# A change to a kernel

A Trainium2 kernel in Tile. Each change is traced through the code before it is run; then its result is given, and at the end why.

## The inputs

From the reference program:

~~~python
kernel_name = 'mk_conv_preact_d2_conv_nhwc768_6fa7ff'
def setup_inputs(seed: int = 0):
    np.random.seed(seed)
    _w = jnp.asarray
    def _rec_inputs():
        import jax
        import jax.numpy as jnp
        _gk = jax.random.key(seed)
        x = -0.0005963 + 1.001 * jax.random.normal(jax.random.fold_in(_gk, 1), (4, 32, 32, 768), jnp.float32)
        return x
    x = _rec_inputs()
    def _L0_conv_setup():
        import jax, jax.numpy as jnp
        import numpy as np
        NUM_HEADS = 12
        def _get_rel_pos(size: int, rel_pos: jnp.ndarray) -> jnp.ndarray:
            coords = jnp.arange(size)[:, None] - jnp.arange(size)[None, :] + (size - 1)
            return rel_pos[coords]
        key = jax.random.key(seed)
        ks = jax.random.split(key, 6)
        C = 768
        hd = C // NUM_HEADS
        H = W = 32
        x = jax.random.normal(ks[0], (4, H, W, C), dtype=jnp.float32)
        Wqkv = jax.random.normal(ks[1], (C, 3 * C), dtype=jnp.float32) * 0.02
        Wproj = jax.random.normal(ks[2], (C, C), dtype=jnp.float32) * 0.02
        bproj = jax.random.normal(ks[3], (C,), dtype=jnp.float32) * 0.02
        rel_pos_h = jax.random.normal(ks[4], (2 * H - 1, hd), dtype=jnp.float32) * 0.02
        rel_pos_w = jax.random.normal(ks[5], (2 * W - 1, hd), dtype=jnp.float32) * 0.02
        return {'x': x, 'Wqkv': Wqkv, 'Wproj': Wproj, 'bproj': bproj, 'rel_pos_h': rel_pos_h, 'rel_pos_w': rel_pos_w}
    _L0_conv_all = _L0_conv_setup()
    _L0_conv_in = {k: v for k, v in _L0_conv_all.items() if k in ('Wqkv', 'Wproj', 'bproj', 'rel_pos_h', 'rel_pos_w', )}
    del _L0_conv_all
    def _L1_conv_setup():
        import jax, jax.numpy as jnp
        import numpy as np
        NUM_HEADS = 12
        def _rel_index(size):
            return jnp.arange(size)[:, None] - jnp.arange(size)[None, :] + (size - 1)
        key = jax.random.key(seed)
        ks = jax.random.split(key, 7)
        B, H, W, C = (192, 14, 14, 768)
        d = C // NUM_HEADS
        L = 2 * 14 - 1
        return {'x': jax.random.normal(ks[0], (B, H, W, C), dtype=jnp.float32), 'qkv_w': jax.random.normal(ks[1], (3 * C, C), dtype=jnp.float32) * 0.02, 'qkv_b': jax.random.normal(ks[2], (3 * C,), dtype=jnp.float32) * 0.02, 'proj_w': jax.random.normal(ks[3], (C, C), dtype=jnp.float32) * 0.02, 'proj_b': jax.random.normal(ks[4], (C,), dtype=jnp.float32) * 0.02, 'rel_pos_h': jax.random.normal(ks[5], (L, d), dtype=jnp.float32) * 0.02, 'rel_pos_w': jax.random.normal(ks[6], (L, d), dtype=jnp.float32) * 0.02}
    _L1_conv_all = _L1_conv_setup()
    _L1_conv_in = {k: v for k, v in _L1_conv_all.items() if k in ('qkv_w', 'qkv_b', 'proj_w', 'proj_b', 'rel_pos_h', 'rel_pos_w', )}
    del _L1_conv_all
    return {
        "x": x,
        "L0_conv_Wqkv": _L0_conv_in["Wqkv"],
        "L0_conv_Wproj": _L0_conv_in["Wproj"],
        "L0_conv_bproj": _L0_conv_in["bproj"],
        "L0_conv_rel_pos_h": _L0_conv_in["rel_pos_h"],
        "L0_conv_rel_pos_w": _L0_conv_in["rel_pos_w"],
        "L1_conv_qkv_w": _L1_conv_in["qkv_w"],
        "L1_conv_qkv_b": _L1_conv_in["qkv_b"],
        "L1_conv_proj_w": _L1_conv_in["proj_w"],
        "L1_conv_proj_b": _L1_conv_in["proj_b"],
        "L1_conv_rel_pos_h": _L1_conv_in["rel_pos_h"],
        "L1_conv_rel_pos_w": _L1_conv_in["rel_pos_w"],
    }
~~~

## The kernel

This version passes the check below.

~~~python
from contextlib import ExitStack
import concourse.bass as bass
import concourse.tile as tile
from concourse import mybir
from concourse._compat import with_exitstack
FP = mybir.dt.float32
AF = mybir.ActivationFunctionType
ALU = mybir.AluOpType
ENGINES = {getattr(mybir.EngineType, e) for e in ("PE", "DVE", "Activation", "Pool", "SP")}
P = 128
B, HW, C = 4, 32, 768
S = HW * HW
NH, D = 12, 64
NC = C // P
NT = S // P
NG, GS = 32, C // 32
EPS = 1e-5
SCALE = D ** -0.5
HALF = 512
LAYERS = 2
NP = NH // 2
FULL = 2 * HW - 1
BIG = 3.0e38
NX, NY = 2 * NC, NC + NC // 2
TOP, LOW = slice(0, D), slice(D, P)
@with_exitstack
def attention_blocks(ctx: ExitStack, tc: tile.TileContext, a: dict, out: bass.AP):
    nc = tc.nc
    PSUM = bass.MemoryType.PSUM
    const = ctx.enter_context(tc.tile_pool(name="const", bufs=1))
    wpool = ctx.enter_context(tc.tile_pool(name="weights", bufs=1))
    wopool = ctx.enter_context(tc.tile_pool(name="wo", bufs=2))
    xpool = ctx.enter_context(tc.tile_pool(name="x", bufs=1))
    apool = ctx.enter_context(tc.tile_pool(name="attn", bufs=11))
    qkpool = ctx.enter_context(tc.tile_pool(name="qk", bufs=2))
    vpool = ctx.enter_context(tc.tile_pool(name="v", bufs=3))
    scpool = ctx.enter_context(tc.tile_pool(name="sc", bufs=6))
    tbpool = ctx.enter_context(tc.tile_pool(name="tb", bufs=3))
    ptpool = ctx.enter_context(tc.tile_pool(name="pt", bufs=2))
    relpool = ctx.enter_context(tc.tile_pool(name="rel", bufs=3))
    iopool = ctx.enter_context(tc.tile_pool(name="io", bufs=4))
    small = ctx.enter_context(tc.tile_pool(name="small", bufs=4))
    dram = ctx.enter_context(tc.tile_pool(name="scratch", bufs=1, space=bass.MemoryType.DRAM))
    dram2 = ctx.enter_context(tc.tile_pool(name="scratch2", bufs=2, space=bass.MemoryType.DRAM))
    ps_s = ctx.enter_context(tc.tile_pool(name="ps_s", bufs=2, space=PSUM))
    ps_m = ctx.enter_context(tc.tile_pool(name="ps_m", bufs=2, space=PSUM))
    mid = [dram.tile([C, S], FP, tag=f"mid{b}", name=f"mid{b}") for b in range(B)]
    srcs = [[a["x"][b] for b in range(B)], mid]
    dsts = [mid, [out[b] for b in range(B)]]
    images = [(l, b) for l in range(LAYERS) for b in range(B)]
    NI = len(images)
    NPAIR = NI * NP
    w_of, wo_of = {}, {}
    tiles = [xpool.tile([P, HALF], FP, tag=f"x{k}", name=f"x{k}") for k in range(NX + NY)]
    x_of, y_of = {0: tiles[:NX]}, {0: tiles[NX:]}
    def make_room(im):
        x, y = x_of[im - 1], y_of[im - 1]
        x_of[im] = spare(im - 1) + y[:3]
        y_of[im] = y[3:NC] + x[NC:]
    def spare(im):
        return y_of[im][NC:] + x_of[im][:NC]
    def load_x(im, c, i, to=None):
        l, b = images[im]
        to = x_of[im][i * NC + c] if to is None else to
        nc.sync.dma_start(
            out=to, in_=srcs[l][b][c * P : (c + 1) * P, i * HALF : (i + 1) * HALF]
        )
    def load_w(g, which):
        im, pair = divmod(g, NP)
        if which == 2:
            w = wpool.tile([P, NC, 2 * P], FP, tag="wv", name=f"wv_{g}")
            src = a[f"wv{images[im][0]}"][pair // 2]
        else:
            w = wpool.tile([P, NC, P], FP, tag=f"w{which}", name=f"w_{g}_{which}")
            src = a[f"wqk{images[im][0]}"][pair, which]
        w_of[g, which] = w
        nc.sync.dma_start(out=w, in_=src.rearrange("p (c o) -> p c o", c=NC))
    for c in range(NC):
        for i in range(2):
            load_x(0, c, i)
    for which in range(3):
        load_w(0, which)
    tabs = {}
    def load_table(l):
        tabs[l] = const.tile([P, 2, 2 * HW], FP, tag="tab", name=f"tab{l}")
        nc.gpsimd.memset(tabs[l], 0.0)
        for i, ax in enumerate("hw"):
            src = a[f"rel{ax}{l}"]
            nc.sync.dma_start(out=tabs[l][:, i, FULL - src.shape[1] : FULL], in_=src)
    def scale_table(l):
        tab = tabs[l]
        for i, ax in enumerate("hw"):
            n = a[f"rel{ax}{l}"].shape[1]
            if n < FULL:
                nc.gpsimd.tensor_copy(
                    tab[:, i, : FULL - n],
                    tab[:, i, FULL - n : FULL - n + 1].to_broadcast([P, FULL - n]),
                )
        nc.gpsimd.tensor_scalar(tab, tab, 1.0 / SCALE, None, ALU.mult)
        tabs[l] = tab.rearrange("p a r -> p (a r)")
    load_table(0)
    scale_table(0)
    bo = []
    for l in range(LAYERS):
        t = const.tile([P, NC], FP, tag=f"bo{l}", name=f"bo{l}")
        nc.sync.dma_start(out=t, in_=a[f"bo{l}"])
        bo.append(t)
    bqkv = const.tile([P, 3, NP], FP, tag="bqkv", name="bqkv")
    nc.sync.dma_start(out=bqkv, in_=a["bqkv1"].rearrange("p (k n) -> p k n", k=3))
    mv_of = {
        im: const.tile([P, NC, 2], FP, tag=f"mv{im}", name=f"mv_{im}") for im in range(NI)
    }
    half_stats = {}
    def stats(im, c, i, x):
        if i == 0:
            half_stats[im] = small.tile([P, 2, 6], FP, tag="st", name=f"st_{im}_{c}")
        st = half_stats[im]
        nc.vector.bn_stats(st[:, i, :], x)
        if i == 1:
            nc.vector.bn_aggr(mv_of[im][:, c, :], st.rearrange("p i s -> p (i s)"))
    def norm(im):
        per = dram2.tile([C, 2], FP, tag="per", name=f"per_{im}")
        back = dram2.tile([C, 2], FP, tag="back", name=f"back_{im}")
        g = small.tile([NG, 2, GS, 2], FP, tag="g", bufs=1, name=f"g_{im}")
        st = small.tile([NG, 2, 6], FP, tag="gst", bufs=1, name=f"gst_{im}")
        mv = small.tile([NG, 3, 2], FP, tag="gmv", bufs=1, name=f"gmv_{im}")
        nrm = small.tile([P, NC, 2], FP, tag="nrm", bufs=2, name=f"nrm_{im}")
        queue = nc.sync if im else nc.scalar
        def gather():
            queue.dma_start(out=per.rearrange("(c p) s -> p c s", p=P), in_=mv_of[im])
        def by_group():
            queue.dma_start(out=g[:, 0, :, :], in_=per.rearrange("(g k) s -> g k s", k=GS))
        def groups():
            for k in range(2):
                nc.vector.bn_stats(st[:, k, :], g[:, 0, :, k])
                nc.vector.bn_aggr(mv[:, k, :], st[:, k, :])
            nc.vector.tensor_scalar(mv[:, 2, 0:1], mv[:, 0, 1:2], mv[:, 1, 0:1], EPS, ALU.add, ALU.add)
            nc.scalar.activation(mv[:, 2, 1:2], mv[:, 2, 0:1], AF.Sqrt)
        def inverses():
            nc.vector.reciprocal(mv[:, 2, 0:1], mv[:, 2, 1:2])
            for k, x in enumerate((mv[:, 0, 0:1], mv[:, 2, 0:1])):
                nc.vector.tensor_copy(g[:, 1, :, k], x.to_broadcast([NG, GS]))
            queue.dma_start(out=back.rearrange("(g k) s -> g k s", k=GS), in_=g[:, 1, :, :])
        def spread():
            queue.dma_start(out=nrm, in_=back.rearrange("(c p) s -> p c s", p=P))
        def apply(c, i):
            x = x_of[im][i * NC + c]
            nc.vector.tensor_scalar(
                x, x, nrm[:, c, 0:1], nrm[:, c, 1:2], ALU.subtract, ALU.mult
            )
        return {1: gather, 2: by_group, 4: groups, 5: inverses, 7: spread}, apply
    qk_of, v_of, rel_of, t_of = {}, {}, {}, {}
    def plain(g):
        return g % NP == 0 or g == 1
    def add(to, t, x, bias=None):
        if bias is None:
            nc.vector.tensor_tensor(to, t, x, ALU.add)
        else:
            nc.vector.scalar_tensor_tensor(to, t, bias, x, ALU.add, ALU.add)
    def project_in(g, unit):
        im, pair = divmod(g, NP)
        xs, ys = x_of[im], y_of[im]
        if unit == 0:
            for which in range(2):
                tag = "qk"[which]
                qk_of[g, which] = qkpool.tile([P, S], FP, tag=tag, name=f"{tag}_{g}")
        if plain(g):
            which, i = divmod(unit, 2)
            w, x = w_of[g, which], xs[i * NC : (i + 1) * NC]
        else:
            w, x = (
                (w_of[g, 0], xs[:NC]), (w_of[g, 4], ys[NC:]),
                (w_of[g, 3], xs[NC:]), (w_of[g, 1], ys[:NC]),
            )[unit]
        t = ps_m.tile([P, 2, HALF], FP, tag="m", name=f"pj_{g}_{unit}")
        for c in range(len(x)):
            for a in range(2):
                rows = slice(a * D, (a + 1) * D)
                nc.tensor.matmul(
                    t[:, a, :], lhsT=w[rows, c, :], rhs=x[c][rows, :],
                    start=(c == 0), stop=(c == len(x) - 1),
                )
            if c < len(x) - 1:
                yield True
        q = [
            qk_of[g, 0][:, i * HALF : (i + 1) * HALF].rearrange("p (m a) -> p m a", a=4)
            for i in range(2)
        ]
        k = qk_of[g, 1].rearrange("p (a m) -> p a m", a=4)
        k = [k[:, :, i * P : (i + 1) * P] for i in range(2)]
        u = [t[:, a, :].rearrange("p (m a) -> p m a", a=4) for a in range(2)]
        t = [x.rearrange("p m a -> p a m") for x in u]
        bias = [None, None]
        if images[im][0]:
            bias = [bqkv[:, which, pair : pair + 1] for which in range(2)]
        if plain(g):
            to = k[i]
            if which == 0:
                to, t = q[i], u
            if images[im][0] == 0:
                nc.scalar.copy(to, t[0])
            else:
                nc.scalar.activation(to, t[0], AF.Identity, bias=bias[which])
            add(to, t[1], to)
        elif unit == 0:
            nc.scalar.copy(k[0], t[0])
            add(q[0], u[1], k[0].rearrange("p a m -> p m a"), bias[0])
        elif unit == 1:
            add(k[0], t[0], k[0])
            add(k[0], t[1], k[0])
        elif unit == 2:
            add(k[1], t[0], k[0])
            add(q[1], u[1], k[1].rearrange("p a m -> p m a"), bias[0])
        else:
            add(k[1], t[0], k[1], bias[1])
            add(k[0], t[0], k[0], bias[1])
            nc.vector.tensor_tensor(k[0], k[0], t[1], ALU.subtract)
        if unit in ((0, 1) if plain(g) else (0, 2)):
            (later if g else mid).append(lambda: positions(g, 1 if unit else 0))
        if g + 1 < NPAIR:
            if unit == (1 if plain(g) else 0):
                later.append(lambda: load_w(g + 1, 0))
            if unit == 3:
                early.append(lambda: load_w(g + 1, 1))
        yield True
    def sum_weights(g):
        w = w_of[g, 0], w_of[g, 1]
        w3 = w_of[g, 3] = wpool.tile([P, NC, P], FP, tag="w3", name=f"w_{g}_3")
        w4 = w_of[g, 4] = wpool.tile([P, NC // 2, P], FP, tag="w4", name=f"w_{g}_4")
        def first():
            nc.scalar.copy(w3[TOP], w[1][LOW])
        def second():
            nc.gpsimd.tensor_tensor(w3[TOP], w3[TOP], w[1][TOP], ALU.add)
            nc.gpsimd.tensor_tensor(w3[LOW], w3[TOP], w[0][TOP], ALU.subtract)
            nc.scalar.copy(w4[TOP], w3[LOW, :3])
            nc.scalar.copy(w4[LOW], w3[LOW, 3:])
            nc.gpsimd.tensor_tensor(w3[LOW], w[0][LOW], w3[LOW], ALU.subtract)
            nc.gpsimd.tensor_tensor(w[1][TOP], w[0][TOP], w[1][TOP], ALU.subtract)
        return first, second
    def sum_input(im, n):
        xs, ys = x_of[im], y_of[im]
        def of(c):
            return (xs[c], xs[NC + c], ys[c], ys[NC + c % 3]) if 0 <= c < NC else 4 * [None]
        a, b, y, z = of(n)
        if a is not None:
            nc.scalar.copy(y[LOW], b[TOP])
        a, b, y, z = of(n - 1)
        if a is not None:
            nc.gpsimd.tensor_tensor(y[TOP], b[LOW], y[LOW], ALU.subtract)
        a, b, y, z = of(n - 2)
        if a is not None:
            half = TOP if n - 2 < 3 else LOW
            nc.vector.tensor_tensor(z[half], y[TOP], a[TOP], ALU.add)
            if n - 2 < 3:
                nc.scalar.copy(y[LOW], z[TOP])
        a, b, y, z = of(n - 3)
        if a is not None:
            nc.vector.tensor_tensor(y[LOW], (y if n - 3 < 3 else z)[LOW], a[LOW], ALU.subtract)
        for c in range(3 * n - 18, 3 * n - 15) if n in (6, 7) else ():
            a, b, y, z = of(c)
            (nc.gpsimd if c in (0, 3, 4) else nc.vector).tensor_tensor(
                b[TOP], b[TOP], a[TOP], ALU.subtract
            )
    def project_values(g, i):
        im, pair = divmod(g, NP)
        xs, w = x_of[im], w_of[g, 2]
        if i == 0:
            for h in range(2):
                v_of[g + h] = vpool.tile([P, NT, P], FP, tag="v", name=f"v_{g + h}")
        t = ps_m.tile([P, 2, 2, 2 * P], FP, tag="m", name=f"pv_{g}_{i}")
        for k in range(2):
            at = 2 * (i % 2) + k
            for c in range(NC):
                for a in range(2):
                    rows = slice(a * D, (a + 1) * D)
                    nc.tensor.matmul(
                        t[:, a, k, :],
                        lhsT=xs[i // 2 * NC + c][rows, at * P : (at + 1) * P], rhs=w[rows, c, :],
                        start=(c == 0), stop=(c == NC - 1),
                    )
                if c % 2 and (k, c) != (1, NC - 1):
                    yield True
        for h in range(2):
            to = v_of[g + h][:, 2 * i : 2 * i + 2, :]
            cols = slice(h * P, (h + 1) * P)
            part = v_of[g + h][:, 2 * i + 4 : 2 * i + 6, :] if i < 2 and g else to
            if i < 2 or g == 0:
                nc.scalar.copy(part, t[:, 0, :, cols])
            else:
                nc.vector.tensor_tensor(to, t[:, 0, :, cols], to, ALU.add)
            nc.vector.tensor_tensor(to, t[:, 1, :, cols], part, ALU.add)
        if i == 3 and g + 2 < NPAIR:
            later.append(lambda: load_w(g + 2, 2))
        yield True
    def positions(g, i):
        l = images[g // NP][0]
        q = qk_of[g, 0]
        if i == 0:
            t_of[g] = dram2.tile([S, 2 * P], FP, tag="tdr", name=f"tdr_{g}")
        ps = ps_m.tile([P, 2, 4, P], FP, tag="m", name=f"tp_{g}_{i}")
        for j in range(4):
            for h in range(2):
                rows = slice(h * D, (h + 1) * D)
                at = 4 * i + j
                nc.tensor.matmul(
                    ps[:, h, j, :], lhsT=q[rows, at * P : (at + 1) * P], rhs=tabs[l][rows, :],
                    start=True, stop=True,
                )
        td = t_of[g]
        for k in range(2):
            if g + 1 < NPAIR:
                t = iopool.tile([P, 2, 2, P], FP, tag="res", name=f"t_{g}_{i}_{k}")
            else:
                t = spare(g // NP)[4 + 2 * i + k].rearrange("p (j h r) -> p j h r", j=2, h=2)
            nc.scalar.copy(t, ps[:, :, 2 * k : 2 * k + 2, :].rearrange("p h j r -> p j h r"))
            at = (2 * i + k) * 2 * P
            nc.scalar.dma_start(
                out=td[at : at + 2 * P, :].rearrange("(j p) r -> p j r", p=P),
                in_=t.rearrange("p j h r -> p j (h r)"),
            )
        if i == 1:
            later.append(lambda: diagonals(g))
    def diagonals(g):
        td = t_of[g]
        rel_of[g] = []
        for half in range(2):
            rel = relpool.tile([P, 2, 2, NT // 2, HW], FP, tag="rel", name=f"rel_{g}_{half}")
            rel_of[g].append(rel)
            for h in range(2):
                for ax in range(2):
                    for y in range(4):
                        step = P * 2 * P - (4 if ax == 0 else 0)
                        at = HW * y * 2 * P + h * P + HW - 1 + 2 * HW * ax - (y if ax == 0 else 0)
                        src = bass.AP(
                            td.tensor, td.offset + at + half * (NT // 2) * step,
                            [[2 * P - ax, HW], [step, NT // 2], [1, HW]],
                        )
                        (nc.scalar if h and not g else nc.sync).dma_start(
                            out=rel[32 * y : 32 * y + 32, h, ax, :, :], in_=src
                        )
    sc_of, st_of, tb_of, pt_of, attn_of = {}, {}, {}, {}, {}
    def biases(g, n):
        rel, m = rel_of[g][n // 4], n % 4
        for h in range(2):
            sc = scpool.tile([P, HW, HW], FP, tag="sc", name=f"sc_{g}_{n}_{h}")
            sc_of[g, n, h] = sc
            shape = [P, 4, 8, HW]
            nc.gpsimd.tensor_tensor(
                sc.rearrange("p (a k) (u l) -> p a l (k u)", a=4, l=8),
                rel[:, h, 0, m, :].unsqueeze(1).unsqueeze(2).to_broadcast(shape),
                rel[:, h, 1, m, :].rearrange("p (l a) -> p a l", a=4).unsqueeze(3).to_broadcast(shape),
                ALU.add,
            )
    def scores(g, n):
        q, k = qk_of[g, 0], qk_of[g, 1]
        ps = [ps_s.tile([P, S], FP, tag="s", name=f"s_{g}_{n}_{h}") for h in range(2)]
        for i in range(2):
            cols = slice(i * HALF, (i + 1) * HALF)
            for h in range(2):
                rows = slice(h * D, (h + 1) * D)
                nc.tensor.matmul(
                    ps[h][:, cols], lhsT=q[rows, n * P : (n + 1) * P], rhs=k[rows, cols],
                    start=True, stop=True,
                )
        scale = SCALE if g // NP < B else SCALE * SCALE
        st = small.tile([P, 3, 2], FP, tag="sm", name=f"sm_{g}_{n}")
        st_of[g, n] = st
        for h in range(2):
            sc = sc_of[g, n, h].rearrange("p k j -> p (k j)")
            nc.vector.tensor_tensor_reduce(
                out=sc, in0=ps[h], in1=sc, scale=-scale, scalar=BIG, op0=ALU.add, op1=ALU.min,
                accum_out=st[:, 0, h : h + 1],
            )
            nc.scalar.activation(
                sc, sc, AF.Exp, bias=st[:, 0, h : h + 1], scale=-1.0,
                accum_out=st[:, 1, h : h + 1],
            )
    def divide(g, n):
        st = st_of[g, n]
        nc.vector.reciprocal(st[:, 2, :], st[:, 1, :])
        for h in range(2):
            sc = sc_of[g, n, h].rearrange("p k j -> p (k j)")
            if h == 0:
                nc.gpsimd.tensor_scalar(sc, sc, st[:, 2, h : h + 1], 1.0, ALU.mult, ALU.mult)
            else:
                nc.scalar.activation(sc, sc, AF.Copy, scale=st[:, 2, h : h + 1])
    def turn(g, n):
        quarter, j = divmod(n, 2)
        for h in range(2):
            if j == 0:
                tb_of[h] = tbpool.tile([P, HW, 2, HW], FP, tag="tb", name=f"tb_{g}_{n}_{h}")
            tb = tb_of[h]
            nc.vector.transpose(tb[:, :, j, :], sc_of[g, n, h])
            if j == 1:
                td = dram2.tile([P, S * 2], FP, tag=f"td{h}", name=f"td_{g}_{n}_{h}")
                nc.sync.dma_start(out=td, in_=tb.rearrange("p k n i -> p (k n i)"))
                (behind if quarter % 2 else behind2).append(
                    lambda queue=None, h=h, td=td: read_back(g, quarter, h, td, queue)
                )
    def read_back(g, quarter, h, td, queue=None):
        pt = ptpool.tile([P, 4, NT, 2 * HW], FP, tag=f"pt{h}", name=f"pt_{g}_{quarter}_{h}")
        pt_of[g, quarter, h] = pt
        (queue or nc.sync).dma_start(
            out=pt.rearrange("p r k t -> p r (k t)"),
            in_=td.rearrange("(r j) (a t) -> (j a) r t", r=4, a=4),
        )
    def weigh(g, quarters):
        half, first = divmod(quarters[0], 2)
        if first == 0:
            attn_of[g, half] = apool.tile([P, HALF], FP, tag="attn", name=f"attn_{g}_{half}")
        n = len(quarters)
        av = ps_m.tile([P, S], FP, tag="m", name=f"av_{g}_{quarters[0]}")[:, : n * 2 * P]
        for at, quarter in enumerate(quarters):
            for k in range(NT):
                for h in range(2):
                    rows = slice(h * D, (h + 1) * D)
                    nc.tensor.matmul(
                        av[rows, at * 2 * P : (at + 1) * 2 * P], lhsT=v_of[g][:, k, rows],
                        rhs=pt_of[g, quarter, h][:, :, k, :], start=(k == 0), stop=(k == NT - 1),
                    )
        at = first * 2 * P
        to = attn_of[g, half][:, at : at + n * 2 * P].rearrange("p (q n r i) -> p q r n i", q=n, n=2, r=4)
        av = av.rearrange("p (q r n i) -> p q r n i", q=n, n=2, r=4)
        im, pair = divmod(g, NP)
        if images[im][0] == 0:
            nc.vector.tensor_copy(to, av)
        else:
            for q in range(n):
                nc.vector.tensor_scalar(to[:, q], av[:, q], bqkv[:, 2, pair : pair + 1], None, ALU.add)
    def cuts(im):
        return [0, NC // 2, NC] if im + 1 < NI else [0, NC // 2, NC - 1, NC]
    parts = [
        (im, p, o, i) for im in range(NI) for p in range(2 if im + 1 < NI else 1)
        for o in range(NC) for i in range(2)
    ]
    place = {part: at for at, part in enumerate(parts)}
    part_of, res_of = {}, {}
    fetched = [0, 0]
    def fetch(upto):
        while fetched[0] <= min(upto, len(parts) - 1):
            im, p, o, i = parts[fetched[0]]
            c0, c1 = cuts(im)[p : p + 2]
            if i == 0:
                w = wopool.tile([P, NC // 2, P], FP, tag="wo", name=f"wo_{im}_{p}_{o}")
                nc.sync.dma_start(
                    out=w[:, : c1 - c0, :],
                    in_=a[f"wo{images[im][0]}"][o][:, c0 * P : c1 * P].rearrange(
                        "p (c o) -> p c o", o=P
                    ),
                )
                for c in range(c0, c1):
                    wo_of[im, o, c] = w[:, c - c0, :]
            fetched[0] += 1
        while fetched[1] <= min(upto, len(parts) - 1):
            im, p, o, i = parts[fetched[1]]
            l, b = images[im]
            if (p, o, i) == (0, 0, 0) and im + 1 < NI:
                part_of[im] = dram2.tile([C, S], FP, tag="part", name=f"part_{im}")
            if im + 1 < NI or 2 * o + i < 4:
                res = iopool.tile([P, HALF], FP, tag="res", name=f"res_{im}_{p}_{o}_{i}")
            else:
                res = spare(im)[2 * o + i - 4]
            res_of[im, p, o, i] = res
            src = srcs[l][b] if p == 0 else part_of[im]
            nc.sync.dma_start(out=res, in_=src[o * P : (o + 1) * P, i * HALF : (i + 1) * HALF])
            fetched[1] += 1
    def fetch_last():
        l = images[NI - 1][0]
        src = a[f"wo{l}"].rearrange("o p (c k) -> c p o k", c=NC)
        for c in range(NC // 2, NC):
            w = wpool.tile([P, NC, P], FP, tag=("w0", "w1", "w3")[c - 3], name=f"w_last_{c}")
            nc.sync.dma_start(out=w, in_=src[c])
            for o in range(NC):
                wo_of[NI - 1, o, c] = w[:, o, :]
    def project_out(im, p, o, i):
        l, b = images[im]
        end = im + 1 == NI
        rows = slice(o * P, (o + 1) * P)
        cols = slice(i * HALF, (i + 1) * HALF)
        c0, c1 = cuts(im)[p : p + 2]
        t = ps_m.tile([P, S], FP, tag="m", name=f"o_{im}_{p}_{o}_{i}")[:, :HALF]
        for c in range(c0, c1):
            nc.tensor.matmul(
                t, lhsT=wo_of[im, o, c], rhs=attn_of[im * NP + c, i],
                start=(c == c0), stop=(c == c1 - 1),
            )
            if c < c1 - 1:
                yield True
        to = res_of[im, 0 if end else p, o, i]
        if p == 0:
            res = res_of[im, p, o, i]
            nc.vector.scalar_tensor_tensor(to, t, bo[l][:, o : o + 1], res, ALU.add, ALU.add)
        else:
            nc.vector.tensor_tensor(to, t, to, ALU.add)
        if p == 1 and l + 1 < LAYERS:
            stats(im + B, o, i, to)
        dst = (part_of[im] if p == 0 and not end else dsts[l][b])[rows, cols]
        if not end:
            early.append(lambda: nc.sync.dma_start(out=dst, in_=to))
        elif p == 2:
            nc.sync.dma_start(out=dst, in_=to)
        if i == 1 and (im, p, o, i) in place:
            if end and o > 1:
                fetch(place[im, p, o, i] + 4)
        yield True
    early, mid, later, behind, behind2 = [], [], [], [], []
    def run(todo):
        while todo:
            todo.pop(0)()
    def prepare(g):
        todo = [
            (project_in(g, unit), NC // 2 if unit == 1 and not plain(g) else NC)
            for unit in range(4) if g < NPAIR
        ]
        if g % 2:
            return todo + [(project_values(g - 1, i), NC) for i in (2, 3)]
        return todo + [(project_values(g, i), NC) for i in (0, 1) if g < NPAIR]
    def put_out(im, p, groups):
        c0, c1 = cuts(im)[p : p + 2]
        return [(project_out(im, p, at // 2, at % 2), c1 - c0) for at in groups]
    def take(groups, n):
        while groups and n > 0:
            group, count = groups[0]
            if next(group, None) is None:
                groups.pop(0)
            else:
                groups[0] = (group, count - 1)
                n -= 1
        while groups and groups[0][1] == 0:
            for _ in groups.pop(0)[0]:
                pass
    with tc.manual_schedule(engines=ENGINES):
        for c in range(NC):
            for i in range(2):
                stats(0, c, i, x_of[0][i * NC + c])
        stages, apply = norm(0)
        for n in sorted(stages):
            stages[n]()
        for i in range(2):
            for c in range(NC):
                apply(c, i)
        todo = prepare(0)
        take(todo, 2 * NC)
        mid.pop(0)()
        take(todo, NC)
        mid.pop(0)()
        later.pop()()
        take(todo, 2 * NC)
        run(early)
        run(later)
        biases(0, 0)
        scores(0, 0)
        divide(0, 0)
        biases(0, 1)
        units = [(g, n) for g in range(NPAIR) for n in range(NT)]
        for at, (g, n) in enumerate(units):
            im, pair = divmod(g, NP)
            end = im + 1 == NI
            if n == 0:
                shares = [6, 6, 0, 6, 12, 6, 0, 12] if g + 1 >= NPAIR or plain(g + 1) else [9, 6, 0, 6, 6, 6, 0, 12]
                ins = (todo if at == 0 else []) + prepare(g + 1)
                if pair < 3:
                    if at == 0:
                        shares = [12, 6, 0, 6, 12, 6, 0, 0]
                    todo = ins + (put_out(im - 1, 1, range(4 * pair, 4 * pair + 4)) if im else [])
                elif pair < NP - 1:
                    todo = ins + put_out(im, 0, range(4 * pair - 12, 4 * pair - 8))
                    if pair == 3 and not end:
                        stages, apply = norm(im + 1)
                else:
                    todo = ins + put_out(im, 0, range(8, 12))
                    if end:
                        fetch_last()
                        todo += put_out(im, 1, range(12)) + put_out(im, 2, range(0, 12, 2))
                        shares = [6, 6, 0, 6, 6, 2, 0, 4]
            if pair == 4 and not end:
                if n == 0:
                    make_room(im + 1)
                for c in range(3 * n - 3, 3 * n) if 1 <= n <= 4 else ():
                    load_x(im + 1, c % NC, c // NC)
            if (im, pair) == (B - 1, 4) and n in (5, 7):
                (load_table if n == 5 else scale_table)(1)
            run(early)
            early, later = later, early
            upto = 4 * (pair % 3) + 3
            if n == 5 and (im, pair) >= (0, 3):
                fetch(place[((im, 0) if pair >= 3 else (im - 1, 1)) + divmod(upto, 2)])
            ask = [divmod(g + 3, NP)] if n == 1 else []
            if im == 0 and pair < 3:
                ask = [(0, 2 * pair + n // 4)] if n in (1, 4) else []
            for im2, c in ask if im < B else ():
                for i in range(2):
                    if im2 + 1 < B:
                        x = iopool.tile([P, HALF], FP, tag="res", name=f"x_{im2 + 1}_{c}_{i}")
                        load_x(im2 + 1, c, i, x)
                        later.append(lambda im=im2 + 1, c=c, i=i, x=x: stats(im, c, i, x))
            if at + 2 < len(units):
                biases(*units[at + 2])
            if at + 1 < len(units):
                scores(*units[at + 1])
            run(behind)
            behind, behind2 = behind2, behind
            if pair == 3 and n in stages and not end:
                stages[n]()
            share = shares[n]
            first = 3 if n == NT - 1 else 2 if end and pair == NP - 1 and n in (3, 4) else 0
            first = min(first, share)
            take(todo, first)
            share -= first
            turn(g, n)
            if at + 1 < len(units):
                divide(*units[at + 1])
            if pair == 4 and not end:
                for c in {2: (0, 1), 4: (2, 3), 6: (4, 5, 6), 7: range(7, NX)}.get(n, ()):
                    apply(c % NC, c // NC)
            if g + 2 < NPAIR and not plain(g + 2) and n in (6, 7):
                if n == 6:
                    sums = sum_weights(g + 2)
                sums[n - 6]()
            if pair == NP - 1 and not end:
                sum_input(im + 1, n)
            elif g == 0 or pair == 0 and n == 0:
                sum_input(im, n if g == 0 else NT)
            elif g == 1 and n == 0:
                sum_input(0, NT)
            take(todo, share)
            if n == 6:
                weigh(g, (0, 1))
            elif n == 2 and g:
                weigh(g - 1, (2, 3))
        for read in behind:
            read(nc.scalar)
        take(todo, 12)
        for quarter in (2, 3):
            weigh(NPAIR - 1, (quarter,))
        todo = put_out(NI - 1, 2, range(1, 12, 2))
        take(todo, len(todo))
def kernel(
    x, L0_conv_Wqkv, L0_conv_Wproj, L0_conv_bproj, L0_conv_rel_pos_h, L0_conv_rel_pos_w,
    L1_conv_qkv_w, L1_conv_qkv_b, L1_conv_proj_w, L1_conv_proj_b, L1_conv_rel_pos_h,
    L1_conv_rel_pos_w,
):
    import concourse.bacc as bacc
    import numpy as np
    from concourse.bass_utils import run_bass_kernel_spmd
    def by_pair(w):
        w = w.reshape(NC, P, 3, NP, P)[:, :, :2]
        return w.transpose(3, 2, 1, 0, 4).reshape(NP, 2, P, NC * P)
    def by_two(w):
        w = w[:, 2 * C :].reshape(NC, P, NP // 2, 2 * P)
        return w.transpose(2, 1, 0, 3).reshape(NP // 2, P, NC * 2 * P)
    def by_output(w):
        return w.reshape(NC, P, NC, P).transpose(2, 1, 0, 3).reshape(NC, P, NC * P)
    def table(r):
        r = np.asarray(r)[::-1].T
        return np.concatenate([r, r], axis=0)
    arrays = {
        "x": np.asarray(x).reshape(B, S, C).transpose(0, 2, 1),
        "wqk0": by_pair(np.asarray(L0_conv_Wqkv)),
        "wqk1": by_pair(np.asarray(L1_conv_qkv_w).T),
        "wv0": by_two(np.asarray(L0_conv_Wqkv)),
        "wv1": by_two(np.asarray(L1_conv_qkv_w).T),
        "wo0": by_output(np.asarray(L0_conv_Wproj)),
        "wo1": by_output(np.asarray(L1_conv_proj_w).T),
        "bqkv1": np.asarray(L1_conv_qkv_b).reshape(3 * NP, P).T,
        "bo0": np.asarray(L0_conv_bproj).reshape(NC, P).T,
        "bo1": np.asarray(L1_conv_proj_b).reshape(NC, P).T,
        "relh0": table(L0_conv_rel_pos_h),
        "relw0": table(L0_conv_rel_pos_w),
        "relh1": table(L1_conv_rel_pos_h),
        "relw1": table(L1_conv_rel_pos_w),
    }
    arrays = {n: np.ascontiguousarray(v) for n, v in arrays.items()}
    nc = bacc.Bacc("TRN2", target_bir_lowering=False, num_devices=1)
    aps = {n: nc.dram_tensor(f"in_{n}", v.shape, FP, kind="ExternalInput").ap() for n, v in arrays.items()}
    out = nc.dram_tensor("out", (B, C, S), FP, kind="ExternalOutput").ap()
    with tile.TileContext(nc) as tc:
        attention_blocks(tc, aps, out)
    r = run_bass_kernel_spmd(nc, [{f"in_{n}": v for n, v in arrays.items()}], core_ids=[0])
    got = r.results[0]["out"]
    return np.ascontiguousarray(got.transpose(0, 2, 1)).reshape(B, HW, HW, C)
~~~

## The check

Each version is built for the chip and then run in the instruction-level simulator with its race detector on. The run must end, and the outputs must be finite and agree with the reference within bounds. A version can fail by a data race, a semaphore race, a deadlock, NaN or inf, wrong values, a read of memory that it has not written, or a refusal by the build. The simulator fills memory that was never written with NaN and refuses most reads of bytes that still belong to an earlier tile. Tile gives a tile its slot at its first write; tiles of one tag take their slots in the order in which the code first writes them, while other ready work may be reordered; a deadlock over slots is found when the kernel is built.

## Change 1, to the kernel above

~~~diff
--- before.py
+++ after.py
@@ -37,7 +37,8 @@
     scpool = ctx.enter_context(tc.tile_pool(name="sc", bufs=6))
     tbpool = ctx.enter_context(tc.tile_pool(name="tb", bufs=3))
     ptpool = ctx.enter_context(tc.tile_pool(name="pt", bufs=2))
-    relpool = ctx.enter_context(tc.tile_pool(name="rel", bufs=3))
+    rel0pool = ctx.enter_context(tc.tile_pool(name="rel0", bufs=3))
+    rel1pool = ctx.enter_context(tc.tile_pool(name="rel1", bufs=2))
     iopool = ctx.enter_context(tc.tile_pool(name="io", bufs=4))
     small = ctx.enter_context(tc.tile_pool(name="small", bufs=4))
     dram = ctx.enter_context(tc.tile_pool(name="scratch", bufs=1, space=bass.MemoryType.DRAM))
@@ -58,7 +59,7 @@
         x_of[im] = spare(im - 1) + y[:3]
         y_of[im] = y[3:NC] + x[NC:]
     def spare(im):
-        return y_of[im][NC:] + x_of[im][:NC]
+        return x_of[im][:NC] + y_of[im][NC:]
     def load_x(im, c, i, to=None):
         l, b = images[im]
         to = x_of[im][i * NC + c] if to is None else to
@@ -166,18 +167,19 @@
                 qk_of[g, which] = qkpool.tile([P, S], FP, tag=tag, name=f"{tag}_{g}")
         if plain(g):
             which, i = divmod(unit, 2)
-            w, x = w_of[g, which], xs[i * NC : (i + 1) * NC]
+            w, x = 2 * [w_of[g, which]], xs[i * NC : (i + 1) * NC]
         else:
+            w0, w1, w3 = w_of[g, 0], w_of[g, 1], w_of[g, 3]
             w, x = (
-                (w_of[g, 0], xs[:NC]), (w_of[g, 4], ys[NC:]),
-                (w_of[g, 3], xs[NC:]), (w_of[g, 1], ys[:NC]),
+                ((w0, w0), xs[:NC]), ((w0, w3[:, 3:]), ys[NC:]),
+                ((w3, w0), xs[NC:]), ((w1, w1), ys[:NC]),
             )[unit]
         t = ps_m.tile([P, 2, HALF], FP, tag="m", name=f"pj_{g}_{unit}")
         for c in range(len(x)):
             for a in range(2):
                 rows = slice(a * D, (a + 1) * D)
                 nc.tensor.matmul(
-                    t[:, a, :], lhsT=w[rows, c, :], rhs=x[c][rows, :],
+                    t[:, a, :], lhsT=w[a][rows, c, :], rhs=x[c][rows, :],
                     start=(c == 0), stop=(c == len(x) - 1),
                 )
             if c < len(x) - 1:
@@ -205,6 +207,7 @@
         elif unit == 0:
             nc.scalar.copy(k[0], t[0])
             add(q[0], u[1], k[0].rearrange("p a m -> p m a"), bias[0])
+            sum_weights_last(g)
         elif unit == 1:
             add(k[0], t[0], k[0])
             add(k[0], t[1], k[0])
@@ -218,25 +221,25 @@
         if unit in ((0, 1) if plain(g) else (0, 2)):
             (later if g else mid).append(lambda: positions(g, 1 if unit else 0))
         if g + 1 < NPAIR:
-            if unit == (1 if plain(g) else 0):
+            if unit == (1 if plain(g) else 2):
                 later.append(lambda: load_w(g + 1, 0))
             if unit == 3:
                 early.append(lambda: load_w(g + 1, 1))
         yield True
     def sum_weights(g):
-        w = w_of[g, 0], w_of[g, 1]
+        w0, w1 = w_of[g, 0], w_of[g, 1]
         w3 = w_of[g, 3] = wpool.tile([P, NC, P], FP, tag="w3", name=f"w_{g}_3")
-        w4 = w_of[g, 4] = wpool.tile([P, NC // 2, P], FP, tag="w4", name=f"w_{g}_4")
         def first():
-            nc.scalar.copy(w3[TOP], w[1][LOW])
+            nc.scalar.copy(w3[TOP], w1[LOW])
         def second():
-            nc.gpsimd.tensor_tensor(w3[TOP], w3[TOP], w[1][TOP], ALU.add)
-            nc.gpsimd.tensor_tensor(w3[LOW], w3[TOP], w[0][TOP], ALU.subtract)
-            nc.scalar.copy(w4[TOP], w3[LOW, :3])
-            nc.scalar.copy(w4[LOW], w3[LOW, 3:])
-            nc.gpsimd.tensor_tensor(w3[LOW], w[0][LOW], w3[LOW], ALU.subtract)
-            nc.gpsimd.tensor_tensor(w[1][TOP], w[0][TOP], w[1][TOP], ALU.subtract)
+            nc.gpsimd.tensor_tensor(w3[TOP], w3[TOP], w1[TOP], ALU.add)
+            nc.gpsimd.tensor_tensor(w3[LOW], w3[TOP], w0[TOP], ALU.subtract)
+            nc.gpsimd.tensor_tensor(w1[TOP], w0[TOP], w1[TOP], ALU.subtract)
         return first, second
+    def sum_weights_last(g):
+        w0, w3 = w_of[g, 0], w_of[g, 3]
+        nc.scalar.copy(w0[TOP, :3], w3[LOW, :3])
+        nc.gpsimd.tensor_tensor(w0[LOW], w0[LOW], w3[LOW], ALU.subtract)
     def sum_input(im, n):
         xs, ys = x_of[im], y_of[im]
         def of(c):
@@ -296,7 +299,8 @@
         l = images[g // NP][0]
         q = qk_of[g, 0]
         if i == 0:
-            t_of[g] = dram2.tile([S, 2 * P], FP, tag="tdr", name=f"tdr_{g}")
+            t_of[g] = dram2.tile([S, P], FP, tag="tdr", name=f"tdr_{g}")
+            rel_of[g] = [None, None, rel1pool.tile([P, 2, NT, HW], FP, tag="rel1", name=f"rel1_{g}")]
         ps = ps_m.tile([P, 2, 4, P], FP, tag="m", name=f"tp_{g}_{i}")
         for j in range(4):
             for h in range(2):
@@ -306,49 +310,46 @@
                     ps[:, h, j, :], lhsT=q[rows, at * P : (at + 1) * P], rhs=tabs[l][rows, :],
                     start=True, stop=True,
                 )
-        td = t_of[g]
-        for k in range(2):
-            if g + 1 < NPAIR:
-                t = iopool.tile([P, 2, 2, P], FP, tag="res", name=f"t_{g}_{i}_{k}")
-            else:
-                t = spare(g // NP)[4 + 2 * i + k].rearrange("p (j h r) -> p j h r", j=2, h=2)
-            nc.scalar.copy(t, ps[:, :, 2 * k : 2 * k + 2, :].rearrange("p h j r -> p j h r"))
-            at = (2 * i + k) * 2 * P
-            nc.scalar.dma_start(
-                out=td[at : at + 2 * P, :].rearrange("(j p) r -> p j r", p=P),
-                in_=t.rearrange("p j h r -> p j (h r)"),
-            )
+        if g + 1 < NPAIR:
+            t = iopool.tile([P, 4, 2, D], FP, tag="res", name=f"t_{g}_{i}")
+        else:
+            t = spare(g // NP)[4 + i].rearrange("p (j h r) -> p j h r", j=4, h=2)
+        nc.scalar.copy(t, ps[:, :, :, D:].rearrange("p h j r -> p j h r"))
+        nc.scalar.dma_start(
+            out=t_of[g][i * HALF : (i + 1) * HALF, :].rearrange("(j p) r -> p j r", p=P),
+            in_=t.rearrange("p j h r -> p j (h r)"),
+        )
+        def rows_axis():
+            rel = rel_of[g][i] = rel0pool.tile([P, 2, 4, HW], FP, tag="rel0", name=f"rel0_{g}_{i}")
+            for j in range(4):
+                for y in range(4):
+                    of, at = slice(32 * y, 32 * y + 32), HW - 1 - 4 * (4 * i + j) - y
+                    nc.scalar.copy(rel[of, :, j, :], ps[of, :, j, at : at + HW])
+        last.append(rows_axis)
         if i == 1:
             later.append(lambda: diagonals(g))
     def diagonals(g):
         td = t_of[g]
-        rel_of[g] = []
-        for half in range(2):
-            rel = relpool.tile([P, 2, 2, NT // 2, HW], FP, tag="rel", name=f"rel_{g}_{half}")
-            rel_of[g].append(rel)
-            for h in range(2):
-                for ax in range(2):
-                    for y in range(4):
-                        step = P * 2 * P - (4 if ax == 0 else 0)
-                        at = HW * y * 2 * P + h * P + HW - 1 + 2 * HW * ax - (y if ax == 0 else 0)
-                        src = bass.AP(
-                            td.tensor, td.offset + at + half * (NT // 2) * step,
-                            [[2 * P - ax, HW], [step, NT // 2], [1, HW]],
-                        )
-                        (nc.scalar if h and not g else nc.sync).dma_start(
-                            out=rel[32 * y : 32 * y + 32, h, ax, :, :], in_=src
-                        )
+        for h in range(2):
+            for y in range(4):
+                src = bass.AP(
+                    td.tensor, td.offset + HW * y * P + h * D + HW - 1,
+                    [[P - 1, HW], [P * P, NT], [1, HW]],
+                )
+                (nc.scalar if h and not g else nc.sync).dma_start(
+                    out=rel_of[g][2][32 * y : 32 * y + 32, h, :, :], in_=src
+                )
     sc_of, st_of, tb_of, pt_of, attn_of = {}, {}, {}, {}, {}
     def biases(g, n):
-        rel, m = rel_of[g][n // 4], n % 4
+        rel0, rel1 = rel_of[g][n // 4][:, :, n % 4, :], rel_of[g][2][:, :, n, :]
         for h in range(2):
             sc = scpool.tile([P, HW, HW], FP, tag="sc", name=f"sc_{g}_{n}_{h}")
             sc_of[g, n, h] = sc
             shape = [P, 4, 8, HW]
             nc.gpsimd.tensor_tensor(
                 sc.rearrange("p (a k) (u l) -> p a l (k u)", a=4, l=8),
-                rel[:, h, 0, m, :].unsqueeze(1).unsqueeze(2).to_broadcast(shape),
-                rel[:, h, 1, m, :].rearrange("p (l a) -> p a l", a=4).unsqueeze(3).to_broadcast(shape),
+                rel0[:, h, :].unsqueeze(1).unsqueeze(2).to_broadcast(shape),
+                rel1[:, h, :].rearrange("p (l a) -> p a l", a=4).unsqueeze(3).to_broadcast(shape),
                 ALU.add,
             )
     def scores(g, n):
@@ -503,7 +504,7 @@
             if end and o > 1:
                 fetch(place[im, p, o, i] + 4)
         yield True
-    early, mid, later, behind, behind2 = [], [], [], [], []
+    early, mid, later, last, behind, behind2 = [], [], [], [], [], []
     def run(todo):
         while todo:
             todo.pop(0)()
@@ -542,8 +543,10 @@
         todo = prepare(0)
         take(todo, 2 * NC)
         mid.pop(0)()
+        run(last)
         take(todo, NC)
         mid.pop(0)()
+        run(last)
         later.pop()()
         take(todo, 2 * NC)
         run(early)
@@ -557,7 +560,7 @@
             im, pair = divmod(g, NP)
             end = im + 1 == NI
             if n == 0:
-                shares = [6, 6, 0, 6, 12, 6, 0, 12] if g + 1 >= NPAIR or plain(g + 1) else [9, 6, 0, 6, 6, 6, 0, 12]
+                shares = [6, 6, 0, 6, 12, 6, 0, 12] if g + 1 >= NPAIR or plain(g + 1) else [6, 9, 0, 6, 6, 6, 0, 12]
                 ins = (todo if at == 0 else []) + prepare(g + 1)
                 if pair < 3:
                     if at == 0:
@@ -610,20 +613,24 @@
             turn(g, n)
             if at + 1 < len(units):
                 divide(*units[at + 1])
+            run(last)
             if pair == 4 and not end:
                 for c in {2: (0, 1), 4: (2, 3), 6: (4, 5, 6), 7: range(7, NX)}.get(n, ()):
+                    if n == 7 and c % 2 == 0:
+                        take(todo, 3)
+                        share -= 3
                     apply(c % NC, c // NC)
             if g + 2 < NPAIR and not plain(g + 2) and n in (6, 7):
                 if n == 6:
-                    sums = sum_weights(g + 2)
-                sums[n - 6]()
+                    combine = sum_weights(g + 2)
+                combine[n - 6]()
+            take(todo, share)
             if pair == NP - 1 and not end:
                 sum_input(im + 1, n)
-            elif g == 0 or pair == 0 and n == 0:
-                sum_input(im, n if g == 0 else NT)
-            elif g == 1 and n == 0:
-                sum_input(0, NT)
-            take(todo, share)
+            elif g == 0:
+                sum_input(0, n)
+            elif g == 1 and n == 0 or pair == 0 and n == 0:
+                sum_input(im, NT)
             if n == 6:
                 weigh(g, (0, 1))
             elif n == 2 and g:
~~~

### Trace

1. The hunks in order.
 - Pools: `rel` (3 bufs) becomes `rel0` (3) and `rel1` (2).
 - `spare` returns `x[:NC]` before `y[NC:]`.
 - `project_in` takes one weight per row half; tag `w4` is gone.
 - `sum_weights_last` is issued after unit 0 and rewrites `w0`. `load_w(g+1,0)` moves to unit 2.
 - `sum_weights` leaves D in `w3[LOW]`.
 - `positions` sends only columns 64..127 through DRAM `tdr` [S,128]. The row axis is copied from PSUM into `rel0` by a deferred `rows_axis` in list `last`.
 - `diagonals` reads the width axis only; `biases` indexes two tiles.
 - `run(last)` is added in two prologue places and after `divide`.
 - Shares go from 9,6 to 6,9. Pair 4, n=7 gets extra takes, and `sum_input` moves after `take(todo, share)`.

2. Space. The old `rel` tile is 2·2·4·32·4 = 2048 B, times 3 = 6144 B, and `w4` was 1536 B: 7680 B. New: `rel0` 1024·3 plus `rel1` 2048·2 = 7168 B. SBUF use falls by 512 B. PSUM pools are unchanged.

3. Row-axis indices. The old source for partition 32y+w of tile n starts at column `HW - 1 - y` with -4 per tile. The new one is `HW - 1 - 4 * (4 * i + j) - y` with n = 4i+j, which is the same. The extremes are 31 (n=0, y=0) and 31-28-3 = 0, so the last column is at most 62, inside the 64 columns of axis 0. Shapes are [32,2,32] on both sides. Start partitions are 0/32/64/96, and the Trainium skill's PSUM page lets ScalarE read PSUM.

4. Width-axis indices. Row s of `tdr` holds (h, 64 values). Element (w,n,k) is read at 32y·128 + 64h + 31 + 127w + 16384n + k, that is row 128n+32y+w, column 64h+31-w+k, which is the old column shifted by the dropped 64. The largest offset is 12288+64+31+3937+114688+31 = 131039, below 131072. The write `t_of[g][i * HALF : ...]` with j=4 covers all 1024 rows over both i, and t is 4·2·64 = 512 elements. In bounds and fully written.

5. Are `rel0` and `rel1` filled before `biases` reads them? With nonplain shares [6,9,0,6,...], unit 0 ends in (g,0) and appends to `later`, which runs two units on: `positions(g+1,0)` at (g,2). Units 1 and 2 (3+6=9) end in (g,1), so `positions(g+1,1)` runs at (g,3). It appends `diagonals` before the swap, so that runs at (g,4). `biases(g+1,0)` comes at (g,6). Plain shares give the same units. At g=0, n=0 takes 12: six remaining value steps and unit 0 of pair 1, so again n=2, 3, 4. In the prologue both `run(last)` calls and `later.pop()()` (the newest entry, diagonals) precede `biases(0, 0)`.

6. Rotation of the new tags. Fourth in `rel0` order is (1,1), taking (0,0)'s slot at (0,3). Its last reader `biases(0,3)` was issued at (0,1). In the middle, (g+1,0) at (g,2) takes (g-1,1), last read by `biases(g-1,7)` at (g-1,5). `rel1[g+1]` replaces `rel1[g-1]`. Each wait points to earlier work.

7. Can holding `ps` until `rows_axis` exhaust tag "m" (2 slots)? At n=2 and n=3, `first` is 0 there whenever a positions runs: the exception needs `end and pair == NP - 1`, where no next pair exists. Scores use `ps_s`. The next "m" writer, `take(todo, share)` or `weigh`, follows `run(last)`. ScalarE's work ahead of `rows_axis` (Exp, divide) needs nothing from PE but matmuls already issued there. Only one "m" tile is held across that stretch, and no cycle forms.

8. Weight algebra. With D = w1LOW+w1TOP-w0TOP, old w4 was D[:3] in TOP and D[3:] in LOW. Now unit 1 reads `w0[TOP]`, c<3, holding D[:3] by `nc.scalar.copy(w0[TOP, :3], w3[LOW, :3])`, and `w3[:, 3:]` LOW = D[3:]. Unit 2 reads w3TOP and w0LOW-D. Unit 3 still reads the altered w1. All four agree. Unit 0 reads raw `w0`, and the rewrite is coded after its last matmul, so the write-after-read is a tracked dependency. GpSimd touches SBUF only.

9. Does the later `load_w` still arrive in time? With nonplain shares unit 2 ends at (g,1), so w0 for g+2 loads at (g,3), and w1 loads after unit 3 (n=3, `early`) at (g,4). `sum_weights(g+2)` starts at (g,6). Where g+1 is plain, as for g=0, unit 3 finishes at n=4 and w1 loads at n=5, still before 6. The single `w3` slot has its last readers in (g,1).

10. `spare` reuse. At pair 4, loads at n=1 and 2 fill old x[0..5], last read by unit 0 at n=0. n=3 fills y[6..8], last read by unit 1 at n=1. n=4 fills y[0..2], last read by unit 3 at n=3. Values i=2,3 read only xs[NC:], which go to the new y and are written in pair 5. In the last image t uses spare[4], spare[5] = x[4], x[5] at (46,2) and (46,3), after unit 0. `fetch` takes x[0..3] at (46,5) and x[4], x[5] later, after the store of t, which is a tracked dependency.

11. `sum_input` after the take. For g=0, b[TOP] changes at n=6,7. Shares 12+6+6+12+6 = 42 exhaust value 1 plus all of `prepare(1)` by n=5, so raw x has been read. In pair 5, plain units and values end at n=5. The `NT` call writes ys[5] LOW at n=0 of the next pair; unit 3 reads it at n=3, and unit 1 at n=1 reads z, already complete. The rewritten `elif` reaches (im, NT) for both g=1 and pair 0.

12. Pair 4, n=7: share 12, minus `first` 3, minus 3 at c=8 and at c=10 leaves 3. The four output groups of three steps still total 12, and their residuals were fetched at n=5.

13. Tag `res`, 4 slots: x pairs at n=1, one t at each of n=2 and n=3 instead of two, and four residuals at n=5 whose consumers come at n=7 with stores at the next n=0. Pressure is lower than before.

14. Weighing: no step leaves a fault. The riskiest access is the deferred PSUM read in `rows_axis`, closed by `run(last)` standing before `take(todo, share)`. Next is the in-place change of `w0`, closed by its position after unit 0's matmuls and by the later `load_w`. The forecast is that the version passes.

Verdict before the run: it passes the check (chance of passing: 88 in 100).

### Result

The version passed the check.

## Why change 1 passed

A near version deadlocked:

~~~text
DeadlockException: Deadlock detected!
Tile pj_0_3_307 (needed by I-308, InstMatmult from kernel.py::181) is waiting for a slot of tag 'm' of pool 'ps_m' (bufs=2); all of that tag's slots are held by tp_0_0_260, tp_0_1_287.
Tile w_1_1_387 (needed by I-388, InstDMACopy from kernel.py::78) is waiting for a slot of tag 'w1' of pool 'weights' (bufs=1); all of that tag's slots are held by w_0_1_146.
If the tiles on a line above must be live at the same time, raise bufs= for their tag or give some of them another tag.
  line 683, in kernel: with tile.TileContext(nc) as tc:
~~~

From that version to this one:

~~~diff
--- before.py
+++ after.py
@@ -60,5 +60,5 @@
         y_of[im] = y[3:NC] + x[NC:]
     def spare(im):
-        return y_of[im][NC:] + x_of[im][:NC]
+        return x_of[im][:NC] + y_of[im][NC:]
     def load_x(im, c, i, to=None):
         l, b = images[im]
@@ -544,9 +544,10 @@
         take(todo, 2 * NC)
         mid.pop(0)()
+        run(last)
         take(todo, NC)
         mid.pop(0)()
+        run(last)
         later.pop()()
         take(todo, 2 * NC)
-        run(last)
         run(early)
         run(later)
~~~

The place most easily broken is the prologue's use of PSUM tag `m`, which has `bufs=2`. After the change each `positions` call leaves its `ps` tile in use until the deferred `rows_axis` copies the row-axis columns out.

The near version put `run(last)` after `take(todo, 2 * NC)`. By then `positions(0, 0)` and `positions(0, 1)` had both been issued, and neither `rows_axis` had been. That take starts with unit 3, whose tile is `pj_0_3`. Its slot could only come from readers coded after it. The message names exactly this: `pj_0_3_307` waits while all slots of `m` are held by `tp_0_0_260`, `tp_0_1_287`. The wait on `w1` follows, since unit 3 is the last reader of `w_0_1`.

In the passing version `run(last)` follows each `mid.pop(0)()`. The last reader of `tp_0_0` is then coded before unit 2, and that of `tp_0_1` before unit 3, so `pj_0_3` waits only on earlier work. The other hunk, in `spare`, concerns only the `x` tiles, which the message does not name. In the main loop, `run(last)` before `take(todo, share)` does the same work.

The deciding rule, slots of a tag taken in code order with two available while `tc.manual_schedule(engines=ENGINES)` holds each engine to the order written, comes from the check's description, the code and the message. The build found the cycle, so the near version was never run.

On a chip. No chip run of this version is shown, and a pass in the simulator leaves that open.

The trace in hindsight. The forecast was right. Step 7 decided it: it named the real risk, a `ps` tile of tag `m` held until `rows_axis`, and closed it for the main loop with `run(last)` before `take(todo, share)`. It did not walk the prologue, where two such tiles are issued before unit 3. Step 5 cites both prologue `run(last)` calls, but only for data reaching `biases(0, 0)`, not for slots. The near version's deadlock lay in that gap. Step 13 leaves out the `x` pairs also loaded at n=4 while `im == 0 and pair < 3`; no residuals are fetched in those pairs, so its conclusion stands. The pass settles, for the simulator, the `rel0` and `rel1` rotation of step 6 and the in-place `w0` rewrite of step 8.

To carry over. When a change defers the last read of a PSUM tile into a list, count the tag's slots at every later first write of that tag until the list runs, in the prologue as well as in the main loop.
